# A change to a kernel

A Trainium2 kernel in raw Bass. Each change is traced through the code before it is run; then its result is given, and at the end why.

## The inputs

From the reference program:

~~~python
kernel_name = 'mk_cond_resid_d2_seqx_r8_bca9c8'
~~~

The reference program's inputs, by name, type and shape:

~~~text
x: float32 [64, 32, 512]
itok_B_6_15: int32 [64]
itok_B_0_23: int32 [64]
L0_cond_base_weight: float32 [512, 512]
L0_cond_base_bias: float32 [512]
L0_cond_lora_A_w: float32 [32, 16, 512]
L0_cond_lora_B_w: float32 [32, 512, 16]
L1_cond_W: float32 [512, 512]
L1_cond_b: float32 [512]
L1_cond_lora_As: float32 [32, 512, 16]
L1_cond_lora_Bs: float32 [32, 16, 512]
~~~

## The kernel

This version passes the check below.

~~~python
from contextlib import ExitStack
import concourse.bass as bass
from concourse import mybir
F32 = mybir.dt.float32
F32R = mybir.dt.float32r
I32 = mybir.dt.int32
U32 = mybir.dt.uint32
ALU = mybir.AluOpType
P = 128
BATCHES, SEQ, FEATURES = 64, 32, 512
ADAPTERS, RANK = 32, 16
TOKENS = BATCHES * SEQ
SLICES = FEATURES // P
CHUNK = 512
CHUNKS = TOKENS // CHUNK
GROUP_BATCHES = P // RANK
GROUP = GROUP_BATCHES * SEQ
GROUPS = CHUNK // GROUP
CHUNK_BATCHES = CHUNK // SEQ
QUADS = 2
QUAD_BATCHES = GROUP_BATCHES // QUADS
QUAD_ROWS = QUAD_BATCHES * RANK
QUAD = QUAD_BATCHES * SEQ
CHUNK_QUADS = GROUPS * QUADS
LAYERS = 2
LORA_SCALE = (1.0, 2.0)
SP_SLICES, POOL_SLICES = (0, 1), (2, 3)
LORA_LAG = 2
H_STEPS = 4
DMA = 16
HI, LO = 0, 1
PASSES = ((HI, HI), (HI, LO), (LO, HI))
def lora_layers_kernel(nc, xT, ids, ids_by_row, w, bias, lora_a, lora_b, outT):
    with ExitStack() as ctx:
        def sb(name, shape, dt=F32):
            return ctx.enter_context(nc.sbuf_tensor(name, shape, dt))
        def psum(name, shape):
            return ctx.enter_context(nc.psum_tensor(name, shape, F32))
        def sem(name):
            return ctx.enter_context(nc.semaphore(name))
        def pair(make, name, *args):
            return [make(f"{name}{n}", *args) for n in range(2)]
        def parts(name, shape):
            return [[sb(f"{name}{n}_{part}", shape, F32R) for part in ("hi", "lo")] for n in range(2)]
        x = sb("x_all", [P, SLICES, TOKENS])
        x_parts = pair(sb, "x_parts", [P, 2, SLICES, CHUNK], F32R)
        w_raw = pair(sb, "w_raw", [P, SLICES, FEATURES])
        w_parts = parts("w", [P, SLICES, SLICES, P])
        bias_sb = sb("bias_sb", [P, LAYERS * SLICES])
        a_raw = pair(sb, "a_raw", [P, CHUNK_BATCHES, SLICES, RANK])
        a_parts = pair(sb, "a_parts", [P, SLICES, CHUNK_QUADS, 2, QUAD_ROWS], F32R)
        b_raw = pair(sb, "b_raw", [P, CHUNKS * GROUPS, FEATURES])
        b_parts = parts("b", [P, GROUPS, FEATURES])
        h_other = sb("h_other", [P, GROUPS, 2, QUAD])
        h_both = sb("h_both", [P, GROUPS, 2, QUAD])
        h_sum = sb("h_sum", [P, GROUPS, QUAD])
        h_masked = sb("h_masked", [P, GROUPS, QUAD])
        h_parts = [sb(f"h_{part}", [P, GROUPS, GROUP], F32R) for part in ("hi", "lo")]
        own_in_group = sb("own_in_group", [P, GROUP_BATCHES, SEQ])
        own_batch = sb("own_batch", [P, QUAD_BATCHES, SEQ])
        ids_sb = sb("ids_sb", [1, LAYERS * BATCHES], I32)
        ids_row_sb = sb("ids_row_sb", [P, LAYERS * CHUNKS * GROUPS], I32)
        partition = sb("partition", [P, 1], I32)
        rank_row = sb("rank_row", [P, 1], I32)
        rank_row_f = sb("rank_row_f", [P, 1])
        b_index = sb("b_index", [P, LAYERS * CHUNKS * GROUPS], U32)
        out_bank = [psum(f"out_bank{m}", [P, CHUNK]) for m in range(SLICES)]
        h_bank = [psum(f"h_bank{g}", [P, QUADS, 2, QUAD]) for g in range(GROUPS)]
        ids_landed = sem("ids_landed")
        ids_row_landed = sem("ids_row_landed")
        bias_landed = sem("bias_landed")
        w0_landed = [sem(f"w0_landed{k}") for k in range(SLICES)]
        w1_landed = sem("w1_landed")
        x0_landed = [sem(f"x0_landed{k}") for k in range(SLICES)]
        x1_landed = sem("x_chunk1_landed")
        x_rest_landed = sem("x_rest_landed")
        a_first_landed = [[sem(f"a_landed_phase{q}_group{g}") for g in range(GROUPS)] for q in range(2)]
        a_landed = pair(sem, "a_landed")
        b_landed = [sem(f"b_landed_phase{q}") for q in range(3)]
        b_rest_landed = sem("b_rest_landed")
        stored = sem("stored")
        index_steps = sem("index_steps")
        mask_steps = sem("mask_steps")
        w_hi = pair(sem, "w_hi")
        w_lo = pair(sem, "w_lo")
        x_hi = pair(sem, "x_hi")
        x_lo = pair(sem, "x_lo")
        a_hi = pair(sem, "a_hi")
        a_lo = pair(sem, "a_lo")
        b_hi = pair(sem, "b_hi")
        b_lo = pair(sem, "b_lo")
        h_moved = sem("h_moved")
        h_steps = sem("h_steps")
        h_hi = sem("h_hi")
        h_lo = sem("h_lo")
        h_zero = sem("h_zero")
        bank_evicted = sem("bank_evicted")
        h_ready = sem("h_ready")
        bank_ready = sem("bank_ready")
        xT_v = xT.rearrange("(p k) t -> p k t", k=SLICES)
        outT_v = outT.rearrange("(p k) t -> p k t", k=SLICES)
        w_v = [v.rearrange("(p k) m q -> p k (m q)", k=SLICES) for v in w]
        def chunk_of(c):
            return bass.ds(c * CHUNK, CHUNK)
        def f32(ap):
            return ap.bitcast(F32)
        def a_part(s, part, g):
            return a_parts[s][:, :, g * QUADS:(g + 1) * QUADS, part, :]
        def a_whole(s, g):
            return a_raw[s][:, g * GROUP_BATCHES:(g + 1) * GROUP_BATCHES].rearrange("p b k r -> p k b r")
        def quad_rows(u):
            return slice(u * QUAD_ROWS, (u + 1) * QUAD_ROWS)
        block = ctx.enter_context(nc.Block())
        @block.sync
        def _(sp):
            for k in SP_SLICES:
                sp.dma_start(w_raw[0][:, k, :], w_v[0][:, k, :]).then_inc(w0_landed[k], DMA)
                sp.dma_start(x[:, k, 0:CHUNK], xT_v[:, k, 0:CHUNK]).then_inc(x0_landed[k], DMA)
                if k == 0:
                    sp.dma_start(ids_sb[:], ids).then_inc(ids_landed, DMA)
            sp.wait_ge(ids_landed, DMA)
            id_regs = [sp.alloc_register(f"adapter_id{b}") for b in range(CHUNK_BATCHES)]
            def gather_a(s, n, c, landed):
                sp.load(id_regs, ids_sb[0:1, bass.ds(n * BATCHES + c * CHUNK_BATCHES, CHUNK_BATCHES)])
                for b in range(CHUNK_BATCHES):
                    adapter = sp.snap(id_regs[b], min_val=0, max_val=ADAPTERS - 1)
                    sp.dma_start(a_raw[s][:, b, :, :].rearrange("p k r -> p (k r)"),
                                 lora_a[n][bass.ds(adapter, 1)].rearrange("a p e -> (a p) e")
                                 ).then_inc(landed[b // GROUP_BATCHES], DMA)
            gather_a(0, 0, 0, a_first_landed[0])
            gather_a(1, 0, 1, a_first_landed[1])
            with sp.Fori(0, CHUNKS - 2) as j:
                sp.wait_ge(a_lo[0], GROUPS * (j + 1))
                gather_a(0, 1, j, [a_landed[0]] * GROUPS)
                sp.wait_ge(a_lo[1], GROUPS * (j + 1))
                gather_a(1, 0, j + 2, [a_landed[1]] * GROUPS)
            sp.wait_ge(a_lo[0], GROUPS * (CHUNKS - 1))
            gather_a(0, 1, CHUNKS - 2, [a_landed[0]] * GROUPS)
            sp.wait_ge(a_lo[1], GROUPS * (CHUNKS - 1))
            gather_a(1, 1, CHUNKS - 1, [a_landed[1]] * GROUPS)
        @block.gpsimd
        def _(pool):
            pool.iota(partition[:], pattern=[[0, 1]], base=0, channel_multiplier=1).then_inc(index_steps, 1)
            pool.dma_start(ids_row_sb[:], ids_by_row).then_inc(ids_row_landed, DMA)
            pool.memset(own_in_group[:], 1.0).then_inc(mask_steps, 1)
            for k in POOL_SLICES:
                pool.dma_start(w_raw[0][:, k, :], w_v[0][:, k, :]).then_inc(w0_landed[k], DMA)
                pool.dma_start(x[:, k, 0:CHUNK], xT_v[:, k, 0:CHUNK]).then_inc(x0_landed[k], DMA)
            def gather_b(n, g, landed):
                col = n * CHUNKS * GROUPS + g
                pool.indirect_dma_start(
                    out=b_raw[n][:, g, :], out_offset=None, in_=lora_b[n],
                    in_offset=bass.IndirectOffsetOnAxis(ap=b_index[:, col:col + 1], axis=0),
                ).then_inc(landed, DMA)
            def load_chunk(c, landed):
                pool.dma_start(x[:, :, c * CHUNK:(c + 1) * CHUNK],
                               xT_v[:, :, c * CHUNK:(c + 1) * CHUNK]).then_inc(landed, DMA)
            load_chunk(1, x1_landed)
            pool.wait_ge(index_steps, 4)
            for g in range(GROUPS):
                gather_b(0, g, b_landed[0])
            pool.wait_ge(mask_steps, 1)
            pool.affine_select(out=own_in_group[:], in_=own_in_group[:], compare_op=ALU.is_ge, fill=0.0,
                               base=0, pattern=[[-RANK, GROUP_BATCHES], [0, SEQ]],
                               channel_multiplier=1).then_inc(mask_steps, 1)
            pool.wait_ge(mask_steps, 2)
            pool.affine_select(out=own_in_group[:], in_=own_in_group[:], compare_op=ALU.is_ge, fill=0.0,
                               base=RANK - 1, pattern=[[RANK, GROUP_BATCHES], [0, SEQ]],
                               channel_multiplier=-1).then_inc(mask_steps, 1)
            pool.dma_start(bias_sb[:], bias).then_inc(bias_landed, DMA)
            for g in range(GROUPS, 2 * GROUPS):
                gather_b(0, g, b_landed[1])
            pool.wait_ge(a_first_landed[0][GROUPS - 1], DMA * GROUP_BATCHES)
            pool.dma_start(w_raw[1][:], w_v[1]).then_inc(w1_landed, DMA)
            for g in range(GROUPS):
                gather_b(1, g, b_landed[2])
            pool.wait_ge(a_first_landed[1][GROUPS - 1], DMA * GROUP_BATCHES)
            load_chunk(2, x_rest_landed)
            def b_low(s, n, c, phases_of_set):
                pool.wait_ge(b_hi[s], phases_of_set + 1)
                pool.tensor_tensor(b_parts[s][LO][:], b_raw[n][:, bass.ds(c * GROUPS, GROUPS), :],
                                   f32(b_parts[s][HI][:]), ALU.subtract).then_inc(b_lo[s], 1)
            def low_parts(s, n, c, phases_of_set):
                for g in range(GROUPS):
                    pool.wait_ge(a_hi[s], GROUPS * phases_of_set + g + 1)
                    pool.tensor_tensor(a_part(s, LO, g), a_whole(s, g), f32(a_part(s, HI, g)), ALU.subtract
                                       ).then_inc(a_lo[s], 1)
                b_low(s, n, c, phases_of_set)
            b_low(1, 0, 1, 0)
            for c in range(2, CHUNKS):
                if c > 2:
                    load_chunk(c, x_rest_landed)
                for g in range(c * GROUPS, (c + 1) * GROUPS):
                    gather_b(0, g, b_rest_landed)
            for g in range(GROUPS, CHUNKS * GROUPS):
                gather_b(1, g, b_rest_landed)
            with pool.Fori(0, CHUNKS - 2) as j:
                low_parts(0, 1, j, j + 1)
                low_parts(1, 0, j + 2, j + 1)
            low_parts(0, 1, CHUNKS - 2, CHUNKS - 1)
            low_parts(1, 1, CHUNKS - 1, CHUNKS - 1)
        @block.scalar
        def _(act):
            act.wait_ge(index_steps, 2)
            nc.scalar.copy(rank_row_f[:], rank_row[:]).then_inc(index_steps, 1)
            def x_high(s, c, k):
                nc.scalar.copy(x_parts[s][:, HI, k, :], x[:, k, chunk_of(c)]).then_inc(x_hi[s], 1)
            def a_high(s, g):
                nc.scalar.copy(a_part(s, HI, g), a_whole(s, g)).then_inc(a_hi[s], 1)
            def b_high(s, n, c):
                nc.scalar.copy(b_parts[s][HI][:], b_raw[n][:, bass.ds(c * GROUPS, GROUPS), :]
                               ).then_inc(b_hi[s], 1)
            def h_move(q):
                for g in range(GROUPS):
                    act.wait_ge(h_ready, GROUPS * q + g + 1)
                    for u in range(QUADS):
                        nc.scalar.copy(h_other[quad_rows(u), g, :, :],
                                       h_bank[g][quad_rows(1 - u), u, :, :]).then_inc(h_moved, 1)
            def h_high(q):
                for g in range(GROUPS):
                    act.wait_ge(h_steps, H_STEPS * (GROUPS * q + g + 1))
                    for u in range(QUADS):
                        nc.scalar.copy(h_parts[HI][quad_rows(u), g, u * QUAD:(u + 1) * QUAD],
                                       h_masked[quad_rows(u), g, :]).then_inc(h_hi, 1)
            def phase(s, n, c, q, phases_of_set):
                act.wait_ge(bank_ready, SLICES * (q - 1))
                for k in range(SLICES):
                    x_high(s, c, k)
                h_move(q - 1)
                act.wait_ge(a_landed[s], DMA * CHUNK_BATCHES * phases_of_set)
                for g in range(GROUPS):
                    a_high(s, g)
                b_high(s, n, c)
                h_high(q - 1)
            def store(c, q):
                for m in range(SLICES):
                    act.wait_ge(bank_evicted, SLICES * q + m + 1)
                    act.dma_start(outT_v[:, m, chunk_of(c)], x[:, m, chunk_of(c)]).then_inc(stored, DMA)
            for k in range(SLICES):
                act.wait_ge(x0_landed[k], DMA)
                x_high(0, 0, k)
            act.wait_ge(a_first_landed[0][0], DMA * GROUP_BATCHES)
            a_high(0, 0)
            act.wait_ge(x1_landed, DMA)
            for k in range(SLICES):
                x_high(1, 1, k)
            act.wait_ge(a_first_landed[0][1], DMA * GROUP_BATCHES)
            a_high(0, 1)
            act.wait_ge(b_landed[0], DMA * GROUPS)
            b_high(0, 0, 0)
            h_move(0)
            h_high(0)
            act.wait_ge(a_first_landed[1][0], DMA * GROUP_BATCHES)
            a_high(1, 0)
            act.wait_ge(b_landed[1], DMA * GROUPS)
            b_high(1, 0, 1)
            act.wait_ge(a_first_landed[1][1], DMA * GROUP_BATCHES)
            a_high(1, 1)
            act.wait_ge(w1_landed, DMA)
            for k in range(SLICES):
                nc.scalar.copy(w_parts[1][HI][:, k, :, :], w_raw[1][:, k, :]).then_inc(w_hi[1], 1)
            act.wait_ge(b_landed[2], DMA * GROUPS)
            def phase_l1(j):
                act.wait_ge(bank_evicted, SLICES * (2 * j + 1))
                phase(0, 1, j, 2 * j + 2, j + 1)
            phase_l1(0)
            act.wait_ge(x_rest_landed, DMA * (CHUNKS - 2))
            act.wait_ge(b_rest_landed, DMA * GROUPS * (LAYERS * CHUNKS - 3))
            with act.Fori(0, CHUNKS - 2) as j:
                phase(1, 0, j + 2, 2 * j + 3, j + 1)
                store(j, 2 * j + 2)
                phase_l1(j + 1)
            act.wait_ge(bank_evicted, SLICES * (2 * CHUNKS - 2))
            phase(1, 1, CHUNKS - 1, 2 * CHUNKS - 1, CHUNKS - 1)
            store(CHUNKS - 2, 2 * CHUNKS - 2)
            h_move(2 * CHUNKS - 1)
            h_high(2 * CHUNKS - 1)
            store(CHUNKS - 1, 2 * CHUNKS - 1)
            act.wait_ge(stored, DMA * SLICES * CHUNKS)
        @block.vector
        def _(dve):
            for part in (HI, LO):
                dve.memset(f32(h_parts[part][:]), 0.0).then_inc(h_zero, 1)
            dve.wait_ge(index_steps, 1)
            dve.tensor_scalar(rank_row[:], partition[:], RANK - 1, None, ALU.bitwise_and
                              ).then_inc(index_steps, 1)
            dve.wait_ge(index_steps, 3)
            dve.wait_ge(ids_row_landed, DMA)
            dve.tensor_scalar(b_index[:], ids_row_sb[:], float(RANK), rank_row_f[:, 0:1], ALU.mult, ALU.add
                              ).then_inc(index_steps, 1)
            def w_low(n, k):
                dve.wait_ge(w_hi[n], k + 1)
                dve.tensor_tensor(w_parts[n][LO][:, k, :, :].rearrange("p m q -> p (m q)"),
                                  w_raw[n][:, k, :],
                                  f32(w_parts[n][HI][:, k, :, :]).rearrange("p m q -> p (m q)"),
                                  ALU.subtract).then_inc(w_lo[n], 1)
            def x_low(s, c, phases_of_set):
                for k in range(SLICES):
                    dve.wait_ge(x_hi[s], SLICES * phases_of_set + k + 1)
                    dve.tensor_tensor(x_parts[s][:, LO, k, :], x[:, k, chunk_of(c)],
                                      f32(x_parts[s][:, HI, k, :]), ALU.subtract).then_inc(x_lo[s], 1)
            def mask_and_low(n, q):
                for g in range(GROUPS):
                    before = H_STEPS * (GROUPS * q + g)
                    dve.wait_ge(h_moved, QUADS * (GROUPS * q + g + 1))
                    for u in range(QUADS):
                        dve.tensor_tensor(h_both[quad_rows(u), g, :, :], h_bank[g][quad_rows(u), u, :, :],
                                          h_other[quad_rows(u), g, :, :], ALU.add).then_inc(h_steps, 1)
                    dve.wait_ge(h_steps, before + 2)
                    dve.tensor_tensor(h_sum[:, g, :], h_both[:, g, HI, :], h_both[:, g, LO, :], ALU.add
                                      ).then_inc(h_steps, 1)
                    dve.wait_ge(h_steps, before + 3)
                    dve.scalar_tensor_tensor(
                        out=h_masked[:, g, :], in0=h_sum[:, g, :], scalar=LORA_SCALE[n],
                        in1=own_batch[:].rearrange("p b s -> p (b s)"), op0=ALU.mult, op1=ALU.mult,
                    ).then_inc(h_steps, 1)
                for g in range(GROUPS):
                    for u in range(QUADS):
                        dve.wait_ge(h_hi, QUADS * (GROUPS * q + g) + u + 1)
                        block_of = (quad_rows(u), g, slice(u * QUAD, (u + 1) * QUAD))
                        dve.tensor_tensor(h_parts[LO][block_of], h_masked[quad_rows(u), g, :],
                                          f32(h_parts[HI][block_of]), ALU.subtract).then_inc(h_lo, 1)
            def evict(n, c, q):
                for m in range(SLICES):
                    dve.wait_ge(bank_ready, SLICES * q + m + 1)
                    col = n * SLICES + m
                    dve.scalar_tensor_tensor(
                        out=x[:, m, chunk_of(c)], in0=out_bank[m][:], scalar=bias_sb[:, col:col + 1],
                        in1=x[:, m, chunk_of(c)], op0=ALU.add, op1=ALU.add).then_inc(bank_evicted, 1)
            for k in range(SLICES):
                dve.wait_ge(w0_landed[k], DMA)
                dve.tensor_copy(w_parts[0][HI][:, k, :, :].rearrange("p m q -> p (m q)"), w_raw[0][:, k, :]
                                ).then_inc(w_hi[0], 1)
                w_low(0, k)
                dve.wait_ge(x_hi[0], k + 1)
                dve.tensor_tensor(x_parts[0][:, LO, k, :], x[:, k, 0:CHUNK],
                                  f32(x_parts[0][:, HI, k, :]), ALU.subtract).then_inc(x_lo[0], 1)
            def a_low(s, g):
                dve.wait_ge(a_hi[s], g + 1)
                dve.tensor_tensor(a_part(s, LO, g), a_whole(s, g), f32(a_part(s, HI, g)), ALU.subtract
                                  ).then_inc(a_lo[s], 1)
            a_low(0, 0)
            dve.wait_ge(mask_steps, 3)
            dve.tensor_tensor(own_batch[:], own_in_group[:, 0:QUAD_BATCHES, :],
                              own_in_group[:, QUAD_BATCHES:, :], ALU.add).then_inc(mask_steps, 1)
            dve.wait_ge(mask_steps, 4)
            dve.wait_ge(bias_landed, DMA)
            x_low(1, 1, 0)
            a_low(0, 1)
            dve.wait_ge(b_hi[0], 1)
            dve.tensor_tensor(b_parts[0][LO][:], b_raw[0][:, 0:GROUPS, :], f32(b_parts[0][HI][:]),
                              ALU.subtract).then_inc(b_lo[0], 1)
            mask_and_low(0, 0)
            a_low(1, 0)
            evict(0, 0, 0)
            a_low(1, 1)
            x_low(0, 0, 1)
            mask_and_low(0, 1)
            for k in range(SLICES):
                w_low(1, k)
            evict(0, 1, 1)
            with dve.Fori(0, CHUNKS - 2) as j:
                x_low(1, j + 2, j + 1)
                mask_and_low(1, 2 * j + 2)
                evict(1, j, 2 * j + 2)
                x_low(0, j + 1, j + 2)
                mask_and_low(0, 2 * j + 3)
                evict(0, j + 2, 2 * j + 3)
            x_low(1, CHUNKS - 1, CHUNKS - 1)
            mask_and_low(1, 2 * CHUNKS - 2)
            evict(1, CHUNKS - 2, 2 * CHUNKS - 2)
            mask_and_low(1, 2 * CHUNKS - 1)
            evict(1, CHUNKS - 1, 2 * CHUNKS - 1)
        @block.tensor
        def _(pe):
            def base(s, n, m, k, part_of_w, part_of_x, first):
                return nc.tensor.matmul(out_bank[m][:], w_parts[n][part_of_w][:, k, m, :],
                                        x_parts[s][:, part_of_x, k, :], start=first, stop=False)
            def lora_down(s, g):
                for u in range(QUADS):
                    quad = g * QUADS + u
                    for k in range(SLICES):
                        last = nc.tensor.matmul(
                            h_bank[g][:, u, :, :], a_parts[s][:, k, quad, :, :].rearrange("p a c -> p (a c)"),
                            x_parts[s][:, :, k, quad * QUAD:(quad + 1) * QUAD],
                            start=(k == 0), stop=(k == SLICES - 1))
                last.then_inc(h_ready, 1)
            def lora_up(s, m, g):
                for i, (part_of_b, part_of_h) in enumerate(PASSES):
                    last = nc.tensor.matmul(
                        out_bank[m][:, g * GROUP:(g + 1) * GROUP],
                        b_parts[s][part_of_b][:, g, m * P:(m + 1) * P], h_parts[part_of_h][:, g, :],
                        start=False, stop=(g == GROUPS - 1 and i == len(PASSES) - 1))
                return last
            def finish_bank(s, m):
                for g in range(GROUPS):
                    last = lora_up(s, m, g)
                last.then_inc(bank_ready, 1)
            def phase(s, n, q, phases_of_set):
                pe.wait_ge(x_lo[s], SLICES * (phases_of_set + 1))
                for m in range(SLICES):
                    pe.wait_ge(bank_evicted, SLICES * (q - 1) + m + 1)
                    for k in range(SLICES):
                        for i, (part_of_w, part_of_x) in enumerate(PASSES):
                            base(s, n, m, k, part_of_w, part_of_x, k == 0 and i == 0)
                    if m == 0:
                        pe.wait_ge(h_steps, H_STEPS * GROUPS * q)
                        for g in range(GROUPS):
                            pe.wait_ge(a_lo[s], GROUPS * phases_of_set + g + 1)
                            lora_down(s, g)
                    if m == LORA_LAG:
                        pe.wait_ge(b_lo[s], phases_of_set + 1)
                        pe.wait_ge(h_lo, QUADS * GROUPS * (q + 1))
                        for done in range(m):
                            finish_bank(s, done)
                    if m >= LORA_LAG:
                        finish_bank(s, m)
            for k in range(SLICES):
                pe.wait_ge(w_hi[0], k + 1)
                pe.wait_ge(x_hi[0], k + 1)
                for m in range(SLICES):
                    base(0, 0, m, k, HI, HI, k == 0)
                if k == SLICES - 1:
                    break
                pe.wait_ge(w_lo[0], k + 1)
                for m in range(SLICES):
                    base(0, 0, m, k, LO, HI, False)
                pe.wait_ge(x_lo[0], k + 1)
                for m in range(SLICES):
                    base(0, 0, m, k, HI, LO, False)
            pe.wait_ge(x_lo[0], SLICES)
            for g in range(GROUPS):
                pe.wait_ge(a_lo[0], g + 1)
                lora_down(0, g)
            pe.wait_ge(w_lo[0], SLICES)
            for part_of_w, part_of_x in PASSES[1:]:
                for m in range(SLICES):
                    base(0, 0, m, SLICES - 1, part_of_w, part_of_x, False)
            pe.wait_ge(b_lo[0], 1)
            for g in range(GROUPS):
                pe.wait_ge(h_lo, QUADS * (g + 1))
                for m in range(SLICES):
                    last = lora_up(0, m, g)
                    if g == GROUPS - 1:
                        last.then_inc(bank_ready, 1)
            with pe.Fori(0, CHUNKS - 1) as j:
                phase(1, 0, 2 * j + 1, j)
                pe.wait_ge(w_lo[1], SLICES)
                phase(0, 1, 2 * j + 2, j + 1)
            phase(1, 1, 2 * CHUNKS - 1, CHUNKS - 1)
def kernel(x, itok_B_6_15, itok_B_0_23, L0_cond_base_weight, L0_cond_base_bias, L0_cond_lora_A_w,
           L0_cond_lora_B_w, L1_cond_W, L1_cond_b, L1_cond_lora_As, L1_cond_lora_Bs):
    import numpy as np
    import concourse.bacc as bacc
    from concourse.bass_utils import run_bass_kernel_spmd
    def arr(a):
        return np.ascontiguousarray(np.asarray(a))
    def feature_slices(a):
        a = np.asarray(a)
        return arr(a.reshape(a.shape[:-1] + (P, SLICES)).swapaxes(-1, -2))
    ids = np.stack([np.asarray(itok_B_6_15), np.asarray(itok_B_0_23)])
    by_row = np.repeat(ids.reshape(LAYERS, CHUNKS * GROUPS, GROUP_BATCHES).transpose(2, 0, 1), RANK, axis=0)
    ins = {
        "in_xT": arr(np.asarray(x).reshape(TOKENS, FEATURES).T),
        "in_ids": arr(ids.reshape(1, LAYERS * BATCHES)),
        "in_ids_by_row": arr(by_row.reshape(P, LAYERS * CHUNKS * GROUPS)),
        "in_w0": feature_slices(np.asarray(L0_cond_base_weight).T),
        "in_w1": feature_slices(np.asarray(L1_cond_W).T),
        "in_bias": arr(np.concatenate([np.asarray(L0_cond_base_bias).reshape(P, SLICES),
                                       np.asarray(L1_cond_b).reshape(P, SLICES)], axis=1)),
        "in_a0": arr(np.asarray(L0_cond_lora_A_w).transpose(0, 2, 1)).reshape(ADAPTERS, P, SLICES * RANK),
        "in_a1": arr(L1_cond_lora_As).reshape(ADAPTERS, P, SLICES * RANK),
        "in_b0": feature_slices(np.asarray(L0_cond_lora_B_w).transpose(0, 2, 1)).reshape(
            ADAPTERS * RANK, FEATURES),
        "in_b1": feature_slices(L1_cond_lora_Bs).reshape(ADAPTERS * RANK, FEATURES),
    }
    nc = bacc.Bacc("TRN2", target_bir_lowering=False, num_devices=1)
    t = {name: nc.dram_tensor(name, a.shape, mybir.dt.from_np(a.dtype), kind="ExternalInput").ap()
         for name, a in ins.items()}
    out = nc.dram_tensor("out_yT", (FEATURES, TOKENS), F32, kind="ExternalOutput").ap()
    lora_layers_kernel(nc, t["in_xT"], t["in_ids"], t["in_ids_by_row"], (t["in_w0"], t["in_w1"]),
                       t["in_bias"], (t["in_a0"], t["in_a1"]), (t["in_b0"], t["in_b1"]), out)
    r = run_bass_kernel_spmd(nc, [ins], core_ids=[0])
    return arr(r.results[0]["out_yT"].T).reshape(BATCHES, SEQ, FEATURES)
~~~

## The check

Each version is built for the chip and then run in the instruction-level simulator with its race detector on. The run must end, and the outputs must be finite and agree with the reference within bounds. A version can fail by a data race, a semaphore race, a deadlock, NaN or inf, wrong values, a read of memory that it has not written, or a refusal by the build. The simulator fills memory that was never written with NaN and refuses most reads of bytes that still belong to an earlier tile.

## Change 1, to the kernel above

~~~diff
--- before.py
+++ after.py
@@ -26,6 +26,7 @@
 LORA_SCALE = (1.0, 2.0)
 SP_SLICES, POOL_SLICES = (0, 1), (2, 3)
 LORA_LAG = 2
+EARLY = 2
 H_STEPS = 4
 DMA = 16
 HI, LO = 0, 1
@@ -65,6 +66,8 @@
         rank_row_f = sb("rank_row_f", [P, 1])
         b_index = sb("b_index", [P, LAYERS * CHUNKS * GROUPS], U32)
         out_bank = [psum(f"out_bank{m}", [P, CHUNK]) for m in range(SLICES)]
+        first_bank = [psum(f"first_bank{m}", [P, CHUNK]) for m in range(EARLY)] + out_bank[EARLY:]
+        last_bank = [out_bank[SLICES - 1], first_bank[0]]
         h_bank = [psum(f"h_bank{g}", [P, QUADS, 2, QUAD]) for g in range(GROUPS)]
         ids_landed = sem("ids_landed")
         ids_row_landed = sem("ids_row_landed")
@@ -74,10 +77,9 @@
         x0_landed = [sem(f"x0_landed{k}") for k in range(SLICES)]
         x1_landed = sem("x_chunk1_landed")
         x_rest_landed = sem("x_rest_landed")
-        a_first_landed = [[sem(f"a_landed_phase{q}_group{g}") for g in range(GROUPS)] for q in range(2)]
-        a_landed = pair(sem, "a_landed")
+        a_landed = [[sem(f"a_landed{s}_group{g}") for g in range(GROUPS)] for s in range(2)]
         b_landed = [sem(f"b_landed_phase{q}") for q in range(3)]
-        b_rest_landed = sem("b_rest_landed")
+        b_rest_landed = pair(sem, "b_rest_landed")
         stored = sem("stored")
         index_steps = sem("index_steps")
         mask_steps = sem("mask_steps")
@@ -102,6 +104,8 @@
         w_v = [v.rearrange("(p k) m q -> p k (m q)", k=SLICES) for v in w]
         def chunk_of(c):
             return bass.ds(c * CHUNK, CHUNK)
+        def group_of_last_chunk(g):
+            return slice((CHUNKS - 1) * CHUNK + g * GROUP, (CHUNKS - 1) * CHUNK + (g + 1) * GROUP)
         def f32(ap):
             return ap.bitcast(F32)
         def a_part(s, part, g):
@@ -120,24 +124,24 @@
                     sp.dma_start(ids_sb[:], ids).then_inc(ids_landed, DMA)
             sp.wait_ge(ids_landed, DMA)
             id_regs = [sp.alloc_register(f"adapter_id{b}") for b in range(CHUNK_BATCHES)]
-            def gather_a(s, n, c, landed):
+            def gather_a(s, n, c):
                 sp.load(id_regs, ids_sb[0:1, bass.ds(n * BATCHES + c * CHUNK_BATCHES, CHUNK_BATCHES)])
                 for b in range(CHUNK_BATCHES):
                     adapter = sp.snap(id_regs[b], min_val=0, max_val=ADAPTERS - 1)
                     sp.dma_start(a_raw[s][:, b, :, :].rearrange("p k r -> p (k r)"),
                                  lora_a[n][bass.ds(adapter, 1)].rearrange("a p e -> (a p) e")
-                                 ).then_inc(landed[b // GROUP_BATCHES], DMA)
-            gather_a(0, 0, 0, a_first_landed[0])
-            gather_a(1, 0, 1, a_first_landed[1])
+                                 ).then_inc(a_landed[s][b // GROUP_BATCHES], DMA)
+            gather_a(0, 0, 0)
+            gather_a(1, 0, 1)
             with sp.Fori(0, CHUNKS - 2) as j:
                 sp.wait_ge(a_lo[0], GROUPS * (j + 1))
-                gather_a(0, 1, j, [a_landed[0]] * GROUPS)
+                gather_a(0, 1, j)
                 sp.wait_ge(a_lo[1], GROUPS * (j + 1))
-                gather_a(1, 0, j + 2, [a_landed[1]] * GROUPS)
+                gather_a(1, 0, j + 2)
             sp.wait_ge(a_lo[0], GROUPS * (CHUNKS - 1))
-            gather_a(0, 1, CHUNKS - 2, [a_landed[0]] * GROUPS)
+            gather_a(0, 1, CHUNKS - 2)
             sp.wait_ge(a_lo[1], GROUPS * (CHUNKS - 1))
-            gather_a(1, 1, CHUNKS - 1, [a_landed[1]] * GROUPS)
+            gather_a(1, 1, CHUNKS - 1)
         @block.gpsimd
         def _(pool):
             pool.iota(partition[:], pattern=[[0, 1]], base=0, channel_multiplier=1).then_inc(index_steps, 1)
@@ -170,11 +174,11 @@
             pool.dma_start(bias_sb[:], bias).then_inc(bias_landed, DMA)
             for g in range(GROUPS, 2 * GROUPS):
                 gather_b(0, g, b_landed[1])
-            pool.wait_ge(a_first_landed[0][GROUPS - 1], DMA * GROUP_BATCHES)
+            pool.wait_ge(a_landed[0][GROUPS - 1], DMA * GROUP_BATCHES)
             pool.dma_start(w_raw[1][:], w_v[1]).then_inc(w1_landed, DMA)
             for g in range(GROUPS):
                 gather_b(1, g, b_landed[2])
-            pool.wait_ge(a_first_landed[1][GROUPS - 1], DMA * GROUP_BATCHES)
+            pool.wait_ge(a_landed[1][GROUPS - 1], DMA * GROUP_BATCHES)
             load_chunk(2, x_rest_landed)
             def b_low(s, n, c, phases_of_set):
                 pool.wait_ge(b_hi[s], phases_of_set + 1)
@@ -191,13 +195,13 @@
                 if c > 2:
                     load_chunk(c, x_rest_landed)
                 for g in range(c * GROUPS, (c + 1) * GROUPS):
-                    gather_b(0, g, b_rest_landed)
+                    gather_b(0, g, b_rest_landed[0])
+            low_parts(0, 1, 0, 1)
             for g in range(GROUPS, CHUNKS * GROUPS):
-                gather_b(1, g, b_rest_landed)
+                gather_b(1, g, b_rest_landed[1])
             with pool.Fori(0, CHUNKS - 2) as j:
-                low_parts(0, 1, j, j + 1)
                 low_parts(1, 0, j + 2, j + 1)
-            low_parts(0, 1, CHUNKS - 2, CHUNKS - 1)
+                low_parts(0, 1, j + 1, j + 2)
             low_parts(1, 1, CHUNKS - 1, CHUNKS - 1)
         @block.scalar
         def _(act):
@@ -222,61 +226,67 @@
                     for u in range(QUADS):
                         nc.scalar.copy(h_parts[HI][quad_rows(u), g, u * QUAD:(u + 1) * QUAD],
                                        h_masked[quad_rows(u), g, :]).then_inc(h_hi, 1)
-            def phase(s, n, c, q, phases_of_set):
+            def phase(s, n, c, q, phases_of_set, b_source, gathers):
                 act.wait_ge(bank_ready, SLICES * (q - 1))
                 for k in range(SLICES):
                     x_high(s, c, k)
                 h_move(q - 1)
-                act.wait_ge(a_landed[s], DMA * CHUNK_BATCHES * phases_of_set)
-                for g in range(GROUPS):
-                    a_high(s, g)
+                act.wait_ge(b_source, DMA * gathers)
                 b_high(s, n, c)
                 h_high(q - 1)
+                for g in range(GROUPS):
+                    act.wait_ge(a_landed[s][g], DMA * GROUP_BATCHES * (phases_of_set + 1))
+                    a_high(s, g)
             def store(c, q):
                 for m in range(SLICES):
                     act.wait_ge(bank_evicted, SLICES * q + m + 1)
                     act.dma_start(outT_v[:, m, chunk_of(c)], x[:, m, chunk_of(c)]).then_inc(stored, DMA)
+            def store_last():
+                for part in range(SLICES - 1 + GROUPS):
+                    m = min(part, SLICES - 1)
+                    tokens = chunk_of(CHUNKS - 1) if m < SLICES - 1 else group_of_last_chunk(part - m)
+                    act.wait_ge(bank_evicted, SLICES * (2 * CHUNKS - 1) + part + 1)
+                    act.dma_start(outT_v[:, m, tokens], x[:, m, tokens]).then_inc(stored, DMA)
             for k in range(SLICES):
                 act.wait_ge(x0_landed[k], DMA)
                 x_high(0, 0, k)
-            act.wait_ge(a_first_landed[0][0], DMA * GROUP_BATCHES)
+            act.wait_ge(a_landed[0][0], DMA * GROUP_BATCHES)
             a_high(0, 0)
             act.wait_ge(x1_landed, DMA)
             for k in range(SLICES):
                 x_high(1, 1, k)
-            act.wait_ge(a_first_landed[0][1], DMA * GROUP_BATCHES)
+            act.wait_ge(a_landed[0][1], DMA * GROUP_BATCHES)
             a_high(0, 1)
             act.wait_ge(b_landed[0], DMA * GROUPS)
             b_high(0, 0, 0)
             h_move(0)
             h_high(0)
-            act.wait_ge(a_first_landed[1][0], DMA * GROUP_BATCHES)
+            act.wait_ge(a_landed[1][0], DMA * GROUP_BATCHES)
             a_high(1, 0)
             act.wait_ge(b_landed[1], DMA * GROUPS)
             b_high(1, 0, 1)
-            act.wait_ge(a_first_landed[1][1], DMA * GROUP_BATCHES)
+            act.wait_ge(a_landed[1][1], DMA * GROUP_BATCHES)
             a_high(1, 1)
             act.wait_ge(w1_landed, DMA)
             for k in range(SLICES):
                 nc.scalar.copy(w_parts[1][HI][:, k, :, :], w_raw[1][:, k, :]).then_inc(w_hi[1], 1)
-            act.wait_ge(b_landed[2], DMA * GROUPS)
-            def phase_l1(j):
-                act.wait_ge(bank_evicted, SLICES * (2 * j + 1))
-                phase(0, 1, j, 2 * j + 2, j + 1)
-            phase_l1(0)
+            rest_0 = (b_rest_landed[0], GROUPS * (CHUNKS - 2))
+            rest_1 = (b_rest_landed[1], GROUPS * (CHUNKS - 1))
+            act.wait_ge(bank_evicted, SLICES)
+            phase(0, 1, 0, 2, 1, b_landed[2], GROUPS)
             act.wait_ge(x_rest_landed, DMA * (CHUNKS - 2))
-            act.wait_ge(b_rest_landed, DMA * GROUPS * (LAYERS * CHUNKS - 3))
             with act.Fori(0, CHUNKS - 2) as j:
-                phase(1, 0, j + 2, 2 * j + 3, j + 1)
+                phase(1, 0, j + 2, 2 * j + 3, j + 1, *rest_0)
                 store(j, 2 * j + 2)
-                phase_l1(j + 1)
+                act.wait_ge(bank_evicted, SLICES * (2 * j + 3))
+                phase(0, 1, j + 1, 2 * j + 4, j + 2, *rest_1)
             act.wait_ge(bank_evicted, SLICES * (2 * CHUNKS - 2))
-            phase(1, 1, CHUNKS - 1, 2 * CHUNKS - 1, CHUNKS - 1)
+            phase(1, 1, CHUNKS - 1, 2 * CHUNKS - 1, CHUNKS - 1, *rest_1)
             store(CHUNKS - 2, 2 * CHUNKS - 2)
             h_move(2 * CHUNKS - 1)
             h_high(2 * CHUNKS - 1)
-            store(CHUNKS - 1, 2 * CHUNKS - 1)
-            act.wait_ge(stored, DMA * SLICES * CHUNKS)
+            store_last()
+            act.wait_ge(stored, DMA * (SLICES * CHUNKS + GROUPS - 1))
         @block.vector
         def _(dve):
             for part in (HI, LO):
@@ -320,13 +330,15 @@
                         block_of = (quad_rows(u), g, slice(u * QUAD, (u + 1) * QUAD))
                         dve.tensor_tensor(h_parts[LO][block_of], h_masked[quad_rows(u), g, :],
                                           f32(h_parts[HI][block_of]), ALU.subtract).then_inc(h_lo, 1)
-            def evict(n, c, q):
-                for m in range(SLICES):
+            def add_to_x(n, m, tokens, product):
+                col = n * SLICES + m
+                dve.scalar_tensor_tensor(
+                    out=x[:, m, tokens], in0=product, scalar=bias_sb[:, col:col + 1],
+                    in1=x[:, m, tokens], op0=ALU.add, op1=ALU.add).then_inc(bank_evicted, 1)
+            def evict(n, c, q, banks=out_bank, slices=SLICES):
+                for m in range(slices):
                     dve.wait_ge(bank_ready, SLICES * q + m + 1)
-                    col = n * SLICES + m
-                    dve.scalar_tensor_tensor(
-                        out=x[:, m, chunk_of(c)], in0=out_bank[m][:], scalar=bias_sb[:, col:col + 1],
-                        in1=x[:, m, chunk_of(c)], op0=ALU.add, op1=ALU.add).then_inc(bank_evicted, 1)
+                    add_to_x(n, m, chunk_of(c), banks[m][:])
             for k in range(SLICES):
                 dve.wait_ge(w0_landed[k], DMA)
                 dve.tensor_copy(w_parts[0][HI][:, k, :, :].rearrange("p m q -> p (m q)"), w_raw[0][:, k, :]
@@ -351,9 +363,9 @@
             dve.tensor_tensor(b_parts[0][LO][:], b_raw[0][:, 0:GROUPS, :], f32(b_parts[0][HI][:]),
                               ALU.subtract).then_inc(b_lo[0], 1)
             mask_and_low(0, 0)
-            a_low(1, 0)
-            evict(0, 0, 0)
-            a_low(1, 1)
+            for g in range(GROUPS):
+                a_low(1, g)
+            evict(0, 0, 0, first_bank)
             x_low(0, 0, 1)
             mask_and_low(0, 1)
             for k in range(SLICES):
@@ -370,12 +382,21 @@
             mask_and_low(1, 2 * CHUNKS - 2)
             evict(1, CHUNKS - 2, 2 * CHUNKS - 2)
             mask_and_low(1, 2 * CHUNKS - 1)
-            evict(1, CHUNKS - 1, 2 * CHUNKS - 1)
+            evict(1, CHUNKS - 1, 2 * CHUNKS - 1, slices=SLICES - 1)
+            for g in range(GROUPS):
+                dve.wait_ge(bank_ready, SLICES * 2 * CHUNKS + g)
+                add_to_x(1, SLICES - 1, group_of_last_chunk(g),
+                         last_bank[g][:, g * GROUP:(g + 1) * GROUP])
         @block.tensor
         def _(pe):
-            def base(s, n, m, k, part_of_w, part_of_x, first):
-                return nc.tensor.matmul(out_bank[m][:], w_parts[n][part_of_w][:, k, m, :],
-                                        x_parts[s][:, part_of_x, k, :], start=first, stop=False)
+            def base(bank, s, n, m, k, part_of_w, part_of_x, tokens=slice(0, CHUNK)):
+                first = k == 0 and (part_of_w, part_of_x) == PASSES[0]
+                nc.tensor.matmul(bank[:, tokens], w_parts[n][part_of_w][:, k, m, :],
+                                 x_parts[s][:, part_of_x, k, tokens], start=first, stop=False)
+            def base_slice(bank, s, n, m, tokens=slice(0, CHUNK)):
+                for k in range(SLICES):
+                    for part_of_w, part_of_x in PASSES:
+                        base(bank, s, n, m, k, part_of_w, part_of_x, tokens)
             def lora_down(s, g):
                 for u in range(QUADS):
                     quad = g * QUADS + u
@@ -385,69 +406,74 @@
                             x_parts[s][:, :, k, quad * QUAD:(quad + 1) * QUAD],
                             start=(k == 0), stop=(k == SLICES - 1))
                 last.then_inc(h_ready, 1)
-            def lora_up(s, m, g):
+            def both_down(s, q, phases_of_set):
+                pe.wait_ge(h_steps, H_STEPS * GROUPS * q)
+                for g in range(GROUPS):
+                    pe.wait_ge(a_lo[s], GROUPS * phases_of_set + g + 1)
+                    lora_down(s, g)
+            def lora_up(bank, s, m, g, last_of_bank):
                 for i, (part_of_b, part_of_h) in enumerate(PASSES):
                     last = nc.tensor.matmul(
-                        out_bank[m][:, g * GROUP:(g + 1) * GROUP],
+                        bank[:, g * GROUP:(g + 1) * GROUP],
                         b_parts[s][part_of_b][:, g, m * P:(m + 1) * P], h_parts[part_of_h][:, g, :],
-                        start=False, stop=(g == GROUPS - 1 and i == len(PASSES) - 1))
+                        start=False, stop=(last_of_bank and i == len(PASSES) - 1))
                 return last
-            def finish_bank(s, m):
-                for g in range(GROUPS):
-                    last = lora_up(s, m, g)
+            def finish_bank(bank, s, m):
+                for g in range(GROUPS):
+                    last = lora_up(bank, s, m, g, g == GROUPS - 1)
                 last.then_inc(bank_ready, 1)
-            def phase(s, n, q, phases_of_set):
+            def wait_lora_rows(s, q, phases_of_set):
+                pe.wait_ge(b_lo[s], phases_of_set + 1)
+                pe.wait_ge(h_lo, QUADS * GROUPS * (q + 1))
+            def phase(s, n, q, phases_of_set, last_phase=False):
                 pe.wait_ge(x_lo[s], SLICES * (phases_of_set + 1))
                 for m in range(SLICES):
                     pe.wait_ge(bank_evicted, SLICES * (q - 1) + m + 1)
-                    for k in range(SLICES):
-                        for i, (part_of_w, part_of_x) in enumerate(PASSES):
-                            base(s, n, m, k, part_of_w, part_of_x, k == 0 and i == 0)
+                    if last_phase and m == SLICES - 1:
+                        break
+                    base_slice(out_bank[m], s, n, m)
                     if m == 0:
-                        pe.wait_ge(h_steps, H_STEPS * GROUPS * q)
-                        for g in range(GROUPS):
-                            pe.wait_ge(a_lo[s], GROUPS * phases_of_set + g + 1)
-                            lora_down(s, g)
+                        both_down(s, q, phases_of_set)
                     if m == LORA_LAG:
-                        pe.wait_ge(b_lo[s], phases_of_set + 1)
-                        pe.wait_ge(h_lo, QUADS * GROUPS * (q + 1))
+                        wait_lora_rows(s, q, phases_of_set)
                         for done in range(m):
-                            finish_bank(s, done)
+                            finish_bank(out_bank[done], s, done)
                     if m >= LORA_LAG:
-                        finish_bank(s, m)
+                        finish_bank(out_bank[m], s, m)
             for k in range(SLICES):
                 pe.wait_ge(w_hi[0], k + 1)
                 pe.wait_ge(x_hi[0], k + 1)
                 for m in range(SLICES):
-                    base(0, 0, m, k, HI, HI, k == 0)
-                if k == SLICES - 1:
-                    break
+                    base(first_bank[m], 0, 0, m, k, HI, HI)
                 pe.wait_ge(w_lo[0], k + 1)
                 for m in range(SLICES):
-                    base(0, 0, m, k, LO, HI, False)
+                    base(first_bank[m], 0, 0, m, k, LO, HI)
                 pe.wait_ge(x_lo[0], k + 1)
                 for m in range(SLICES):
-                    base(0, 0, m, k, HI, LO, False)
-            pe.wait_ge(x_lo[0], SLICES)
+                    base(first_bank[m], 0, 0, m, k, HI, LO)
+            both_down(0, 0, 0)
+            pe.wait_ge(x_lo[1], SLICES)
+            for m in range(EARLY):
+                base_slice(out_bank[m], 1, 0, m)
+            wait_lora_rows(0, 0, 0)
+            for m in range(SLICES):
+                finish_bank(first_bank[m], 0, m)
+            both_down(1, 1, 0)
+            for m in range(EARLY, SLICES):
+                pe.wait_ge(bank_evicted, m + 1)
+                base_slice(out_bank[m], 1, 0, m)
+            wait_lora_rows(1, 1, 0)
+            for m in range(SLICES):
+                finish_bank(out_bank[m], 1, m)
+            pe.wait_ge(w_lo[1], SLICES)
+            phase(0, 1, 2, 1)
+            with pe.Fori(0, CHUNKS - 2) as j:
+                phase(1, 0, 2 * j + 3, j + 1)
+                phase(0, 1, 2 * j + 4, j + 2)
+            phase(1, 1, 2 * CHUNKS - 1, CHUNKS - 1, last_phase=True)
             for g in range(GROUPS):
-                pe.wait_ge(a_lo[0], g + 1)
-                lora_down(0, g)
-            pe.wait_ge(w_lo[0], SLICES)
-            for part_of_w, part_of_x in PASSES[1:]:
-                for m in range(SLICES):
-                    base(0, 0, m, SLICES - 1, part_of_w, part_of_x, False)
-            pe.wait_ge(b_lo[0], 1)
-            for g in range(GROUPS):
-                pe.wait_ge(h_lo, QUADS * (g + 1))
-                for m in range(SLICES):
-                    last = lora_up(0, m, g)
-                    if g == GROUPS - 1:
-                        last.then_inc(bank_ready, 1)
-            with pe.Fori(0, CHUNKS - 1) as j:
-                phase(1, 0, 2 * j + 1, j)
-                pe.wait_ge(w_lo[1], SLICES)
-                phase(0, 1, 2 * j + 2, j + 1)
-            phase(1, 1, 2 * CHUNKS - 1, CHUNKS - 1)
+                base_slice(last_bank[g], 1, 1, SLICES - 1, slice(g * GROUP, (g + 1) * GROUP))
+                lora_up(last_bank[g], 1, SLICES - 1, g, True).then_inc(bank_ready, 1)
 def kernel(x, itok_B_6_15, itok_B_0_23, L0_cond_base_weight, L0_cond_base_bias, L0_cond_lora_A_w,
            L0_cond_lora_B_w, L1_cond_W, L1_cond_b, L1_cond_lora_As, L1_cond_lora_Bs):
     import numpy as np
~~~

### Trace

1. The hunks in order, with CHUNKS = 2048/512 = 4, GROUPS = 2, QUAD = 128.
   - `EARLY = 2`.
   - `first_bank` adds two PSUM tensors and reuses `out_bank[2:]`; `last_bank = [out_bank[3], first_bank[0]]`.
   - `a_landed[s][g]` replaces `a_first_landed` and the old pair; `b_rest_landed` becomes a pair.
   - `group_of_last_chunk` gives token slices 1536:1792 and 1792:2048.
   - SP's `gather_a` increments `a_landed[s][b // GROUP_BATCHES]`.
   - Pool changes its two waits, splits the `b_rest_landed` counts, and moves `low_parts(0, 1, 0, 1)` before the layer-1 gathers, rotating its loop.
   - Act's `phase` takes a B source and does `a_high` last; `store_last` makes five stores.
   - DVE gains `add_to_x`; `evict` takes banks and a slice count; both `a_low(1, g)` precede the first evict; the last slice is evicted by group.
   - PE writes phase 0 into `first_bank`, starts phase 1 early, unrolls phases 1 and 2, and splits slice 3 of phase 7.

2. PSUM space: `out_bank` is four tensors of 512 fp32, one 2 KiB bank each. The new ones are two more. Each `h_bank` is 2*2*128 = 512 fp32, one bank, and there are two. The sum is 8 banks, 16 KiB per partition, exactly what the Trainium skill gives for PSUM. No SBUF tensor is added.

3. Phase 0 on PE. `base` sets `first` only for k = 0 and (HI, HI), so each of `first_bank[0..3]` starts once. For k = 3 the loop now waits `w_lo[0] >= 4` and `x_lo[0] >= 4`, which DVE gives in its k loop with no need of PE. `both_down(0, 0, 0)` waits `h_steps >= 0`, met at once, then `a_lo[0] >= 1, 2`. The `a_low(0, 1)` on DVE comes after `x_low(1, 1, 0)`, which needs only act copies from landed data. Nothing there needs PE.

4. Early phase 1. `pe.wait_ge(x_lo[1], SLICES)` covers `x_parts[1]`, both parts; `w_parts[0]` is covered by phase 0's waits. `out_bank[0]` and `out_bank[1]` have no earlier user, since phase 0 used `first_bank[0..1]`. Could `out_bank[2]` be overwritten before its phase-0 evict? The code waits `bank_evicted, m + 1`, so 3 then 4, and `evict(0, 0, 0, first_bank)` increments 1 to 4 in slice order. That closes it.

5. Does the order on the engines deadlock there? PE waits `h_lo >= 4` and `b_lo[0] >= 1`. DVE makes `b_lo[0]`, then `mask_and_low(0, 0)`, which needs act's `h_move(0)` and `h_high(0)`; act needs `h_ready` from `both_down(0, 0, 0)`, already issued. Then PE raises `bank_ready` to 4.
   `both_down(1, 1, 0)` needs `h_steps >= 8` and `a_lo[1] >= 1, 2`. DVE's two `a_low(1, g)` need act's `a_high(1, 1)`, which follows `b_landed[1]` and `a_landed[1][1] >= 128`; Pool and SP issue both without PE. DVE then evicts the four banks.
   Phase 1 needs `h_lo >= 8`: act's phase 2 waits `bank_evicted >= 4`, `bank_ready >= 4`, copies x, and calls `h_move(1)`, fed by `both_down(1, 1, 0)`, which precedes PE's wait. The chain runs forward.

6. Reuse of buffers by act's phase q. `bank_ready >= 4 * (q - 1)` means phases up to q - 2 have finished. For q = 2, PE's in-order queue has then finished phase 0's matmuls on `x_parts[0]`, `a_parts[0]`, `b_parts[0]` and `h_parts`. Phase 1's early bases read `x_parts[1]`, not overwritten until q = 3, which waits for 8. `h_bank` is overwritten only after `h_steps >= 8 * q`, which DVE reaches after `h_moved`, so both readers are done.

7. `a_landed` counts. Each group receives 8 DMAs of 16, or 128 per gather, and `phase` waits 128 * (phases_of_set + 1): 256 for q = 2 and 3, 512 for q = 6 and 7. SP makes four gathers per set, so 512 is the final value. Can a later gather fill an earlier wait's count? SP waits `a_lo[s] >= 2 * (j + 1)` before each new gather, which follows the `a_high` of both groups and hence both 128-waits. Pool also waits `a_landed[0][1] >= 128`, unordered with the second gather's issue, but the second gather begins only once the first 128 has arrived, so only the first eight DMAs can meet it.

8. `b_rest_landed`. Set [0]: c = 2, 3 with two gathers each is 4, and `rest_0` waits 4 gathers. Set [1]: g = 2..7 is 6, and `rest_1` waits 2 * 3 = 6. Phase 2 reads groups 0, 1 of layer 1, covered by `b_landed[2]`. All of [0] is issued before `low_parts(0, 1, 0, 1)`, and [1] after it; act needs [1] first at q = 4. Act's phase 2 needs neither, so Pool's wait for `a_hi[0] >= 3` and `b_hi[0] >= 2` is met. Act now emits `b_high` before `a_high`, while Pool takes A first; both come, so no cycle.

9. The loops. Set 0 sees phases 0, 2, 4, 6 with counts 0 to 3. Act and PE j = 0 give q = 3 and 4 with counts 1 and 2; j = 1 gives q = 5 and 6 with 2 and 3. Pool j = 0 does set 1 chunk 2 count 1, then set 0 chunk 1 count 2; j = 1 does chunk 3 count 2 and chunk 2 count 3. DVE's loop uses the same pairs. After phase 3, act's `store(0, 2)` needs `bank_evicted >= 12`, whose PE work needs `h_high(2)`, already done in that phase.

10. The last phase, q = 7. At m = 2 PE waits for B and h rows and finishes banks 0 to 2, leaving `bank_ready` at 28 + 3 = 31. At m = 3 it waits `bank_evicted >= 28` and breaks, so `out_bank[3]` is free. `first_bank[0]` was evicted at `bank_evicted` 1. Group 0 writes columns 0:256 of `out_bank[3]`, group 1 columns 256:512 of `first_bank[0]`, each with its own start. `bank_ready` becomes 32 and 33; DVE waits `SLICES * 2 * CHUNKS + g` = 32, 33. While DVE reads the first, PE writes the other bank, so no collision arises.

11. The last stores. DVE's increments are 29, 30, 31 for slices 0 to 2 and 32, 33 for the groups. `store_last` waits 28 + part + 1, part 0 to 4, with slice 3's halves at parts 3 and 4. Stored DMAs are 12 + 5 = 17, and the final wait is 16 * (16 + 1). `bias_sb` column `n * SLICES + m` is 7 for slice 3 of layer 1, as needed.

12. Operands of the new calls: `scalar_tensor_tensor` has one PSUM tensor input, as the Trainium skill allows for VectorE, and the moving slices of 256 fp32 outputs stay within a bank. The riskiest new access is the unguarded early write of `out_bank[0..1]`, closed by phase 0 using separate `first_bank[0..1]` tensors; next is the reuse of `first_bank[0]`, closed by the `bank_evicted` waits. No fault remains, so a pass is forecast, with the widened use of `a_landed` the only residual doubt.

Verdict before the run: it passes the check (chance of passing: 88 in 100).

### Result

The version passed the check.

## Why change 1 passed

A near version failed with a data race:

~~~text
PsumBankConflict: PSUM bank conflict (core 0): DVE READ(out_bank3) and the earlier PE WRITE(out_bank3) both use PSUM bank 3, partitions 0-31, and nothing orders them: the earlier instruction is PE instruction #716 and engine DVE is only synchronized with PE instructions through #701.
Prior Instruction I-2371 :  PE Matmult out=[dt.float32@out_bank3_set+256:[[512, 128], [1, 256]]] in=[dt.float32r@h_hi_set+256:[[512, 128], [1, 256]], dt.float32r@b1_lo_set+896:[[1024, 128], [1, 128]]] start_tensor_calc=False stop_tensor_calc=True tile_size=(128, 128) tile_position=(0, 0)  update:S[bank_ready]++1
[cut]
~~~

From that version to this one (the hunks that bear on the fault; 3 others are left out):

~~~diff
--- before.py
+++ after.py
@@ -68,4 +68,5 @@
         out_bank = [psum(f"out_bank{m}", [P, CHUNK]) for m in range(SLICES)]
         first_bank = [psum(f"first_bank{m}", [P, CHUNK]) for m in range(EARLY)] + out_bank[EARLY:]
+        last_bank = [out_bank[SLICES - 1], first_bank[0]]
         h_bank = [psum(f"h_bank{g}", [P, QUADS, 2, QUAD]) for g in range(GROUPS)]
         ids_landed = sem("ids_landed")
@@ -386,15 +387,15 @@
                 dve.wait_ge(bank_ready, SLICES * 2 * CHUNKS + g)
                 add_to_x(1, SLICES - 1, group_of_last_chunk(g),
-                         out_bank[SLICES - 1][:, g * GROUP:(g + 1) * GROUP])
+                         last_bank[g][:, g * GROUP:(g + 1) * GROUP])
         @block.tensor
         def _(pe):
-            def base(s, n, m, k, part_of_w, part_of_x, banks=out_bank, tokens=slice(0, CHUNK)):
+            def base(bank, s, n, m, k, part_of_w, part_of_x, tokens=slice(0, CHUNK)):
                 first = k == 0 and (part_of_w, part_of_x) == PASSES[0]
-                nc.tensor.matmul(banks[m][:, tokens], w_parts[n][part_of_w][:, k, m, :],
+                nc.tensor.matmul(bank[:, tokens], w_parts[n][part_of_w][:, k, m, :],
                                  x_parts[s][:, part_of_x, k, tokens], start=first, stop=False)
-            def base_slice(s, n, m, tokens=slice(0, CHUNK)):
+            def base_slice(bank, s, n, m, tokens=slice(0, CHUNK)):
                 for k in range(SLICES):
                     for part_of_w, part_of_x in PASSES:
-                        base(s, n, m, k, part_of_w, part_of_x, tokens=tokens)
+                        base(bank, s, n, m, k, part_of_w, part_of_x, tokens)
             def lora_down(s, g):
                 for u in range(QUADS):
@@ -472,6 +473,6 @@
             phase(1, 1, 2 * CHUNKS - 1, CHUNKS - 1, last_phase=True)
             for g in range(GROUPS):
-                base_slice(1, 1, SLICES - 1, tokens=slice(g * GROUP, (g + 1) * GROUP))
-                lora_up(1, SLICES - 1, g, True).then_inc(bank_ready, 1)
+                base_slice(last_bank[g], 1, 1, SLICES - 1, slice(g * GROUP, (g + 1) * GROUP))
+                lora_up(last_bank[g], 1, SLICES - 1, g, True).then_inc(bank_ready, 1)
 def kernel(x, itok_B_6_15, itok_B_0_23, L0_cond_base_weight, L0_cond_base_bias, L0_cond_lora_A_w,
            L0_cond_lora_B_w, L1_cond_W, L1_cond_b, L1_cond_lora_As, L1_cond_lora_Bs):
~~~

The riskiest place is the last slice of phase 7, which is evicted by group while PE still works on the other group. `bank_ready` reaches 32 after group 0, and DVE's `dve.wait_ge(bank_ready, SLICES * 2 * CHUNKS + g)` then lets it read. PE goes on to group 1 with no wait. `last_bank = [out_bank[SLICES - 1], first_bank[0]]` puts group 1 in another bank, so the overlap is harmless. `first_bank[0]` is free: its phase-0 contents left with the first `bank_evicted` increment, and PE has waited for 28.

The near version kept both groups in `out_bank[SLICES - 1]`. Its message pairs a DVE read of `out_bank3` with PE #716, which writes `out_bank3_set+256`, group 1's columns, with inputs `h_hi` and `b1_lo`: the last pass of `lora_up`. DVE was synchronized only through #701. One group is 12 base and 3 LoRA matmuls, 15 in all, and 716 - 701 = 15, so #701 is likely group 0's last matmul and the read likely group 0's.

The columns were disjoint, but the bank was shared. The deciding rule is stated by both the message and the Trainium skill's PSUM page: two engines must be ordered per bank and quadrant, not per address. The page reports an error and wrong data on trn2; this near version was not run on a chip.

The trace in hindsight. The forecast was right. Step 10 decided it: separate banks for the two groups, the 28 wait, and `bank_ready` at 32 and 33. Step 4 closed the other new PSUM access, the early write of `out_bank[0]` and `out_bank[1]`. Recounted: 8 banks, 128 per group and gather, 31 then 32 and 33, and 17 stores (12 + 5) all agree with the code. The residual doubt about `a_landed` is settled for the checker by the pass; step 7's argument, that each new gather follows `a_lo` and so both 128 waits, stands in the code. No step rested on left-out lines. Step 12 ranked the early write above the split last slice, while the near failure lay in the latter.

To carry over. When a PSUM result is split so that one engine drains the first part while PE fills the next, check that the parts lie in different banks (or quadrants), because disjoint columns do not separate them. Also check that the borrowed bank's last reader is ordered before the new write.
